# A change to a kernel

A Trainium2 kernel in raw Bass. Each change is traced through the code before it is run; then its result is given, and at the end why.

## The inputs

The reference program's inputs, by name, type and shape:

~~~text
L0_attn_x: float32 [8, 512, 128]
L0_attn_time_maa_x: float32 [1, 1, 128]
L0_attn_time_maa: float32 [4, 1, 1, 128]
L0_attn_time_maa_w1: float32 [128, 128]
L0_attn_time_maa_w2: float32 [4, 128, 32]
L0_attn_time_decay: float32 [1, 1, 128]
L0_attn_time_decay_w1: float32 [64, 128]
L0_attn_time_decay_w2: float32 [128, 64]
L0_attn_time_aaaaa: float32 [1, 1, 128]
L0_attn_time_aaa_w1: float32 [16, 128]
L0_attn_time_aaa_w2: float32 [128, 16]
L0_attn_time_kkk_w1: float32 [16, 128]
L0_attn_time_kkk_w2: float32 [128, 16]
L0_attn_gate_w1: float32 [128, 128]
L0_attn_gate_w2: float32 [128, 128]
L0_attn_time_misc_a: float32 [1, 1, 128]
L0_attn_ma_w1: float32 [16, 128]
L0_attn_ma_w2: float32 [128, 16]
L0_attn_time_misc_k: float32 [1, 1, 128]
L0_attn_mk_w1: float32 [16, 128]
L0_attn_mk_w2: float32 [128, 16]
L0_attn_receptance: float32 [128, 128]
L0_attn_key_w: float32 [128, 128]
L0_attn_value: float32 [128, 128]
L0_attn_output: float32 [128, 128]
L0_attn_ln_w: float32 [128]
L0_attn_ln_b: float32 [128]
L0_attn_time_faaaa: float32 [128]
L0_ffn_Wr: float32 [48, 128]
L0_ffn_W1: float32 [48, 4, 128, 128]
L0_ffn_b1: float32 [48, 4, 128]
L0_ffn_W2: float32 [48, 4, 128, 32]
L0_ffn_b2: float32 [48, 4, 32]
L1_attn_Wq: float32 [256, 128]
L1_attn_Wk: float32 [256, 128]
L1_attn_Wv: float32 [128, 128]
L1_attn_Wo: float32 [128, 128]
L1_ffn_Wg: float32 [128, 8]
L1_ffn_W1: float32 [8, 128, 512]
L1_ffn_b1: float32 [8, 512]
L1_ffn_W2: float32 [8, 512, 128]
L1_ffn_b2: float32 [8, 128]
L2_attn_qkv_w: float32 [128, 384]
L2_attn_qkv_b: float32 [384]
L2_attn_out_w: float32 [128, 128]
L2_attn_out_b: float32 [128]
L2_attn_g_attn: float32 [128]
L2_attn_b_attn: float32 [128]
L2_attn_g1: float32 [128]
L2_attn_b1: float32 [128]
L2_attn_g2: float32 [128]
L2_attn_b2: float32 [128]
L2_attn_w_ctx: float32 [128, 128]
L2_attn_w_x: float32 [128, 128]
L2_attn_b_inl: float32 [128]
L2_attn_ff_w1: float32 [128, 512]
L2_attn_ff_b1: float32 [512]
L2_attn_ff_w2: float32 [512, 128]
L2_attn_ff_b2: float32 [128]
L2_ffn_w1_w: float32 [512, 128]
L2_ffn_w1_s: float32 [512]
L2_ffn_w2_w: float32 [512, 128]
L2_ffn_w2_s: float32 [512]
L2_ffn_h1_w: float32 [512, 512]
L2_ffn_h1_s: float32 [512]
L2_ffn_h2_w: float32 [512, 512]
L2_ffn_h2_s: float32 [512]
L2_ffn_w3_w: float32 [128, 512]
L2_ffn_w3_s: float32 [128]
L3_attn_W_in: float32 [128, 812]
L3_attn_W_out: float32 [256, 128]
L3_attn_dt_bias: float32 [4]
L3_attn_B_bias: float32 [4, 128]
L3_attn_C_bias: float32 [4, 128]
L3_attn_B_norm_w: float32 [128]
L3_attn_C_norm_w: float32 [128]
L3_attn_D: float32 [4]
L3_ffn_Wq: float32 [128, 128]
L3_ffn_Wk: float32 [128, 128]
L3_ffn_Wv: float32 [128, 128]
L3_ffn_Wo: float32 [128, 128]
L3_ffn_Wff: float32 [128, 128]
~~~

## The kernel

This version passes the check below. Parts that the changes do not touch are left out, as marked.

~~~python
from contextlib import ExitStack
import numpy as np
import concourse.bass as bass
from concourse import mybir
F32 = mybir.dt.float32
BF16 = mybir.dt.bfloat16
U32 = mybir.dt.uint32
I32 = mybir.dt.int32
ALU = mybir.AluOpType
ACT = mybir.ActivationFunctionType
AX = mybir.AxisListType
B, T, C = 8, 512, 128
NT = B * T
NB = T // 128
# ... lines 15 to 17 left out
def sems(nc, ctx, tag, names, lanes=1):
    made = {n: [nc.alloc_semaphore(f"{tag}_{n}{a}") for a in range(lanes)] for n in names.split()}
    ctx.callback(clear, nc, [s for lane in made.values() for s in lane])
# ... lines 21 to 29 left out
        ps = ctx.enter_context(nc.psum_tensor(f"n{layer}_ps", [128, 2 * L, T], F32))
# ... lines 31 to 81 left out
def rwkv_pre_phase(nc, K):
    XN, cst, W, Qd = K["XN"], K["cst"], K["w0"], K["Qd"]
    KK, EW, BB, KV, VV, RR, BON, GG = range(8)
    with ExitStack() as ctx:
        S = sems(nc, ctx, "rp", "diff xxx mixps mix delta xf lowps lowr low hips hev kksq z "
                 "lateps a ma mk nrm az ez lz w ew wm km f1 f2 k2 kn rn kkn b vps v k3 rk bonps q stored", LANES)
        ps = ctx.enter_context(nc.psum_tensor("rp_ps", [128, LANES, 4, T], F32))
# ... lines 89 to 177 left out
        def _(pe):
            with pe.Fori(0, IT) as i:
# ... lines 180 to 214 left out
                for a in range(LANES):
                    pe.wait_ge(S["a"][a], i + 1)
                    pe.matmul(ps[:, a, 0, :], W("value"), xf[:, a, 3, :],
# ... lines 218 to 268 left out
def scan_and_experts_phase(nc, K):
# ... lines 270 to 272 left out
    H, N = 16, 8
# ... lines 274 to 279 left out
    with ExitStack() as ctx:
        S = sems(nc, ctx, "rs", "loaded vk steps yprod y stored", LANES)
# ... lines 282 to 296 left out
        before = ctx.enter_context(nc.sbuf_tensor("rs_before", [128, N, N], F32))
        outer = ctx.enter_context(nc.sbuf_tensor("rs_outer", [128, N, N], F32))
        X = sems(nc, ctx, "ex", "w xg idx fetched tps xgt hps h yps y added", EL)
# ... lines 300 to 313 left out
        def load(sp, i, a):
            for q in range(6):
                sp.dma_start(land[:, a, q], Qh[q, :, :, bass.ds((i * LANES + a) * CH, CH)]).then_inc(S["loaded"][a], 16)
# ... lines 317 to 331 left out
        def _(g):
            def pairs(i, a):
                g.wait_ge(S["loaded"][a], 96 * (i + 1))
# ... lines 335 to 341 left out
            def products(i, a, first):
                g.wait_ge(Q["beta"][1 - a], i + a)
                kk, b, b_last = land[:, a, KK], land[:, a, BB], land[:, 1 - a, BB, :, CH - 1:CH]
                if first:
# ... lines 346 to 448 left out
        def _(v):
# ... lines 450 to 454 left out
            with v.Fori(0, IT) as i:
                for a in range(LANES):
                    v.wait_ge(S["vk"][a], i + 1)
                    v.wait_ge(Q["beta"][a], i + 1)
                    v.wait_ge(S["loaded"][a], 96 * (i + 1))
# ... lines 460 to 520 left out
def rwkv_out_phase(nc, K):
# ... lines 522 to 525 left out
    with ExitStack() as ctx:
        S = sems(nc, ctx, "ro", "loaded mean cent sq var std rstd yn ynb yb o sps s", L)
        ps = ctx.enter_context(nc.psum_tensor("ro_ps", [128, L, 2, T], F32))
# ... lines 529 to 532 left out
        def _(sp):
            with sp.Fori(0, IT) as i:
                for a in range(L):
                    sp.wait_ge(S["sps"][a], i)
                    sp.dma_start(y[:, a, 0, :], Yv[i * L + a]).then_inc(S["loaded"][a], 16)
                    sp.dma_start(y[:, a, 1:3, :], Qd[6:8, i * L + a].rearrange("q c t -> c q t")).then_inc(S["loaded"][a], 16)
        @block.tensor
        def _(pe):
            with pe.Fori(0, IT) as i:
                for a in range(L):
                    pe.wait_ge(S["loaded"][a], 32 * (i + 1))
# ... lines 544 to 586 left out
def route_phase(nc, K):
# ... lines 588 to 590 left out
    with ExitStack() as ctx:
# ... lines 592 to 595 left out
        xs = ctx.enter_context(nc.sbuf_tensor("rt_xs", [128, 2, T], F32))
# ... lines 597 to 659 left out
def choice_phase(nc, K):
    cst, IDX, WGT, best, at = K["cst"], K["IDX"], K["WGT"], K["BEST"], K["AT"]
    H = K["LOG"].shape[0]
    half = lambda a: slice(64 * a, 64 * a + E)
    with ExitStack() as ctx:
        P = sems(nc, ctx, "ch", "atf turned side flipped at2 val first diff gated rows neg e rsum w cols idx")
# ... lines 666 to 672 left out
        first = ctx.enter_context(nc.sbuf_tensor("ch_first", [128, E], F32))
# ... lines 674 to 696 left out
        def _(v):
# ... lines 698 to 701 left out
            v.tensor_tensor(first[:], t[:, 0, half(0)], fps[:, 0, :], ALU.is_ge).then_inc(P["first"], 1)
# ... lines 703 to 706 left out
            v.wait_ge(P["first"], 1)
            v.wait_ge(P["diff"], 1)
            v.tensor_tensor(diff[:], diff[:], first[:], ALU.mult).then_inc(P["gated"], 1)
# ... lines 710 to 719 left out
def collect_phase(nc, K):
    GX, cst, Acc = K["GX"], K["cst"], K["Acc"]
    Av = Acc.rearrange("(b j p) c -> b p j c", p=128, j=NB)
    with ExitStack() as ctx:
        S = sems(nc, ctx, "co", "loaded tps g", LANES)
# ... lines 725 to 728 left out
        def _(sp):
            with sp.Fori(0, B // LANES) as i:
                for a in range(LANES):
                    sp.wait_ge(S["tps"][a], i)
                    sp.dma_start(acc[:, a], Av[i * LANES + a]).then_inc(S["loaded"][a], 16)
        @block.tensor
        def _(pe):
            with pe.Fori(0, B // LANES) as i:
                for a in range(LANES):
                    pe.wait_ge(S["loaded"][a], 16 * (i + 1))
# ... lines 739 to 750 left out
def choose_phase(nc, K):
# ... lines 752 to 754 left out
    with ExitStack() as ctx:
        S = sems(nc, ctx, "ch", "logps score", LANES)
# ... lines 757 to 769 left out
        def _(pe):
            with pe.Fori(0, IT) as i:
                for a in range(LANES):
                    pe.wait_ge(S["score"][a], i)
# ... lines 774 to 782 left out
        def _(act):
            with act.Fori(0, IT) as i:
                for a in range(LANES):
                    act.wait_ge(S["logps"][a], i + 1)
                    act.activation(rows[:, bass.ds((i * LANES + a) * T, T)], lps[0:E1, a, :],
                                   ACT.Sigmoid).then_inc(S["score"][a], 1)
        @block.sync
        def _(sp):
            for a in range(LANES):
                sp.wait_ge(S["score"][a], IT)
# ... lines 793 to 835 left out
def ffn1_phase(nc, K):
    XN, GX, W, Gd = K["XN"], K["GX"], K["w1"], K["Gd"]
    F = 4
    with ExitStack() as ctx:
        S = sems(nc, ctx, "f1", "gates used x")
        H = sems(nc, ctx, "f1h", "ps act yps t", E1)
# ... lines 842 to 849 left out
        loaded = sems(nc, ctx, "f1l", "loaded")["loaded"]
        block = ctx.enter_context(nc.Block())
        @block.sync
        def _(sp):
            sp.dma_start(w1[:], K["A"]["f1_w1"].rearrange("e d f -> d e f")).then_inc(loaded, 16)
            sp.dma_start(w2[:], K["A"]["f1_w2"].rearrange("e (f p) c -> p e f c", p=128)).then_inc(loaded, 16)
# ... lines 856 to 861 left out
        def _(pe):
            pe.wait_ge(loaded, 32)
# ... lines 864 to 913 left out
def inertia_phase(nc, K):
# ... lines 915 to 918 left out
    with ExitStack() as ctx:
# ... lines 920 to 922 left out
        R = sems(nc, ctx, "inr", "pre u t v xs", L)
        HF = sems(nc, ctx, "inf", "ps h used", L)
        ps = ctx.enter_context(nc.psum_tensor("in_ps", [128, L, 2, T], F32))
# ... lines 926 to 932 left out
        def _(pe):
            with pe.Fori(0, IT) as i:
# ... lines 935 to 941 left out
                for k in range(ITERS):
                    for a in range(L):
                        if k:
                            pe.wait_ge(R["u"][a], i * ITERS + k)
                            pe.wait_ge(R["v"][a], i * ITERS + k)
                            pe.matmul(ps[:, a, 0, :], step_x[:], vel[:, a, :], start=False,
                                      stop=(k == ITERS - 1), skip_group_check=True).then_inc(R["pre"][a], 1)
# ... lines 949 to 953 left out
                        pe.matmul(ps[:, a, 0, :], W("w_x"), xs[:, a, :], start=False, stop=False,
                                  skip_group_check=True).then_inc(R["pre"][a], 1)
# ... lines 956 to 976 left out
        def _(act):
            with act.Fori(0, IT) as i:
# ... lines 979 to 987 left out
                for k in range(ITERS):
                    for a in range(L):
                        act.wait_ge(R["pre"][a], i * ITERS + k + 1)
                        act.wait_ge(R["v"][a], i * ITERS + k)
                        act.activation(u[:, a, :], ps[:, a, 0, :], ACT.Tanh, bias=W("b_inl")).then_inc(R["u"][a], 1)
# ... lines 993 to 1011 left out
        def _(v):
# ... lines 1013 to 1023 left out
            with v.Fori(0, IT) as i:
# ... lines 1025 to 1031 left out
                for k in range(ITERS):
                    for a in range(L):
                        if k:
                            v.wait_ge(R["xs"][a], i * ITERS + k)
                        else:
                            v.wait_ge(S["n"][a], i + 1)
                        v.scalar_tensor_tensor(out=tmp[:, a, :], in0=vel[:, a, :], scalar=0.9, in1=xs[:, a, :],
                                               op0=ALU.mult, op1=ALU.subtract).then_inc(R["t"][a], 1)
                    for a in range(L):
                        v.wait_ge(R["t"][a], i * ITERS + k + 1)
                        v.wait_ge(R["u"][a], i * ITERS + k + 1)
                        if k:
                            v.wait_ge(R["pre"][a], i * ITERS + k + 1)
                        v.tensor_tensor(vel[:, a, :], tmp[:, a, :], u[:, a, :], ALU.add).then_inc(R["v"][a], 1)
                        v.wait_ge(R["v"][a], i * ITERS + k + 1)
                        v.scalar_tensor_tensor(out=xs[:, a, :], in0=vel[:, a, :], scalar=0.01, in1=xs[:, a, :],
                                               op0=ALU.mult, op1=ALU.add).then_inc(R["xs"][a], 1)
                for a in range(L):
                    v.wait_ge(R["xs"][a], i * ITERS + ITERS)
# ... lines 1051 to 1058 left out
TERMS = ((0, 0), (0, 1), (1, 0), (0, 2), (2, 0), (1, 1))
def split_phase(nc, K, tag, src, wq, wk, wv, tiles, dim, bias=None, qscale=1.0):
    X, VA, Pd = K[src], K["VA"], K["Pd"]
    H = 16
    D = VA.shape[-1] - 1
    N = 2 * tiles
    with ExitStack() as ctx:
        S = sems(nc, ctx, tag, "xs vps v ones")
        U = [sems(nc, ctx, f"{tag}{a}", "ps f hi r1 mid lo stored", N) for a in range(1)][0]
        ps = ctx.enter_context(nc.psum_tensor(tag + "_ps", [128, N, T], F32))
        vps = ctx.enter_context(nc.psum_tensor(tag + "_vps", [128, NB, C], F32))
        xs = ctx.enter_context(nc.sbuf_tensor(tag + "_xs", [128, T], F32))
# ... lines 1071 to 1075 left out
        def _(pe):
            with pe.Fori(0, B) as i:
                for n in range(N):
                    pe.wait_ge(U["f"][n], i)
                    w = (wq if n < tiles else wk)[:, (n % tiles) * 128:(n % tiles + 1) * 128]
                    pe.matmul(ps[:, n, :], w, X[:, bass.ds(i * T, T)], start=True, stop=True).then_inc(U["ps"][n], 1)
# ... lines 1082 to 1087 left out
        def _(act):
            with act.Fori(0, B) as i:
                for n in range(N):
                    act.wait_ge(U["ps"][n], i + 1)
                    act.wait_ge(U["r1"][n], i)
                    act.activation(f[:, n, :], ps[:, n, :], ACT.Identity, scale=qscale if n < tiles else 1.0,
                                   bias=0.0 if bias is None else bias[:, n:n + 1]).then_inc(U["f"][n], 1)
                    act.wait_ge(U["f"][n], i + 1)
                    act.wait_ge(U["stored"][n], 16 * i)
                    act.activation(p[:, n, 0, :], f[:, n, :], ACT.Copy).then_inc(U["hi"][n], 1)
                for n in range(N):
                    act.wait_ge(U["r1"][n], i + 1)
                    act.activation(p[:, n, 1, :], r[:, n, :], ACT.Copy).then_inc(U["mid"][n], 1)
        @block.vector
        def _(v):
            v.memset(VA[:], 1.0).then_inc(S["ones"], 1)
            v.wait_ge(S["ones"], 1)
            with v.Fori(0, B) as i:
                v.wait_ge(S["vps"], i)
                v.tensor_copy(xs[:], X[:, bass.ds(i * T, T)]).then_inc(S["xs"], 1)
                for n in range(N):
                    v.wait_ge(U["hi"][n], i + 1)
                    v.wait_ge(U["lo"][n], i)
                    v.tensor_tensor(r[:, n, :], f[:, n, :], p[:, n, 0, :], ALU.subtract).then_inc(U["r1"][n], 1)
                v.wait_ge(S["vps"], i + 1)
                out = VA[:, bass.ds(i * NB, NB), :, 0:D]
# ... lines 1114 to 1116 left out
                else:
                    v.tensor_tensor(out, got, K["w2"]("v_b_row").rearrange("p (h d) -> p h d", h=H).unsqueeze(
                        1).to_broadcast([128, NB, H, D]), ALU.add).then_inc(S["v"], 1)
                for n in range(N):
                    v.wait_ge(U["mid"][n], i + 1)
                    v.tensor_tensor(p[:, n, 2, :], r[:, n, :], p[:, n, 1, :], ALU.subtract).then_inc(U["lo"][n], 1)
        @block.sync
        def _(sp):
            with sp.Fori(0, B) as i:
                for n in range(N):
                    sp.wait_ge(U["lo"][n], i + 1)
                    sp.dma_start(Pd[i, n // tiles, :, (n % tiles) * 128:(n % tiles + 1) * 128].rearrange("c r t -> r c t"),
                                 p[:, n]).then_inc(U["stored"][n], 16)
            for n in range(N):
                sp.wait_ge(U["stored"][n], 16 * B)
def load_stacks(sp, Pd, row, first, n, qs, ks, loaded, D):
    for at, (pq, pk) in enumerate(TERMS):
        for side, part, dst in ((0, pq, qs), (1, pk, ks)):
            src = Pd[row, side, part, first * D:(first + n) * D]
            sp.dma_start(dst[at * D:(at + 1) * D], src.rearrange("(h d) t -> d h t", d=D)).then_inc(loaded, 16)
GROUPS, GH = 4, 4
def open_bank(pe, K, bank):
    pe.matmul(bank, K["zero"][:, 0:128], K["zero"][:], start=True, stop=False, skip_group_check=True)
def causal_phase(nc, K, tag, dst, D, softmax):
    VA, Pd, cst, out = K["VA"], K["Pd"], K["cst"], K[dst]
    H, DV = GROUPS * GH, 8
    R = len(TERMS) * D + (2 if softmax else 0)
    LOADS = 16 * (2 * len(TERMS) + (1 if softmax else 0))
    SC = (float(1 / np.sqrt(D)),) if softmax else (0.25 * 0.5 ** 0.5,)
    with ExitStack() as ctx:
        S = sems(nc, ctx, tag, "ones den num dsb rec y")
        G = sems(nc, ctx, tag + "g", "loaded out va", GROUPS)
        HD = sems(nc, ctx, tag + "h", "score power masked av", H)
        ps = ctx.enter_context(nc.psum_tensor(tag + "_ps", [128, 2, 3 * T], F32))
        O = ctx.enter_context(nc.psum_tensor(tag + "_o", [128, 2, T], F32))
        qs = ctx.enter_context(nc.sbuf_tensor(tag + "_qs", [R, GROUPS, GH, T], BF16))
        ks = ctx.enter_context(nc.sbuf_tensor(tag + "_ks", [R, GROUPS, GH, T], BF16))
        va = ctx.enter_context(nc.sbuf_tensor(tag + "_va", [128, NB, H, DV + 1], F32))
        vc = ctx.enter_context(nc.sbuf_tensor(tag + "_vc", [128, NB, H, DV], F32))
        pw = ctx.enter_context(nc.sbuf_tensor(tag + "_pw", [128, 2, 3, T], F32))
        osb = ctx.enter_context(nc.sbuf_tensor(tag + "_osb", [128, GROUPS, T], F32))
# ... lines 1158 to 1161 left out
        def _(sp):
            if softmax:
                sp.wait_ge(S["ones"], 1)
            with sp.Fori(0, B) as i:
                for g in range(GROUPS):
                    sp.wait_ge(HD["score"][GH * g + GH - 1], i)
                    load_stacks(sp, Pd, i, g * GH, GH, qs[:, g], ks[:, g], G["loaded"][g], D)
                    if softmax:
                        sp.dma_start(qs[R - 2:R, g], K["Md"][i, :, g * GH:(g + 1) * GH]).then_inc(G["loaded"][g], 16)
        @block.tensor
        def _(pe):
            def scores(i, h):
                g = h // GH
                if h % GH == 0:
                    pe.wait_ge(G["loaded"][g], LOADS * (i + 1))
# ... lines 1177 to 1180 left out
                for jk in range(NB):
                    at, n = KEYS_AT[jk], T - 128 * jk
                    k, q = ks[:, g, h % GH, jk * 128:(jk + 1) * 128], qs[:, g, h % GH, jk * 128:T]
# ... lines 1184 to 1191 left out
                last.then_inc(HD["score"][h], 1)
            def values(i, h):
                g = h // GH
                if h % GH == 0:
                    if g >= 2:
                        pe.wait_ge(G["out"][g - 2], i + 1)
# ... lines 1198 to 1200 left out
                pe.wait_ge(G["va"][g], i + 1)
# ... lines 1202 to 1208 left out
            def turn(i, last):
                for h in range(H):
                    if h + 1 < H:
                        scores(i, h + 1)
                    elif not last:
                        scores(i + 1, 0)
                    values(i, h)
                for g in range(GROUPS):
                    pe.wait_ge(G["out"][g], i + 1)
                if not softmax:
                    pe.matmul(O[:, 0, :], cst("ones")[0:1, :], cst("halfcount"), start=True, stop=False)
                for g in range(GROUPS):
                    last = pe.matmul(O[:, 0, :], cst("close_den")[:, g * 128:(g + 1) * 128], osb[:, g, :],
                                     start=(softmax and g == 0), stop=(g == GROUPS - 1))
                last.then_inc(S["den"], 1)
                for g in range(GROUPS):
                    last = pe.matmul(O[:, 1, :], cst("close")[:, g * 128:(g + 1) * 128], osb[:, g, :],
                                     start=(g == 0), stop=(softmax and g == GROUPS - 1), skip_group_check=True)
                if not softmax:
                    for jk in range(NB):
                        last = pe.matmul(O[:, 1, jk * 128:T], vc[:, jk].rearrange("p h d -> p (h d)"), cst("halfwide")[:, 0:T - 128 * jk],
                                         start=False, stop=(jk == NB - 1), skip_group_check=True)
                last.then_inc(S["num"], 1)
            scores(0, 0)
            with pe.Fori(0, B - 1) as i:
                turn(i, False)
            turn(B - 1, True)
        @block.scalar
        def _(act):
            with act.Fori(0, B) as i:
                for h in range(H):
                    act.wait_ge(HD["score"][h], i + 1)
# ... lines 1241 to 1248 left out
        def _(gp):
            with gp.Fori(0, B) as i:
                for g in range(GROUPS):
# ... lines 1252 to 1257 left out
                    gp.tensor_copy(va[:, :, g * GH:(g + 1) * GH, :],
                                   VA[:, bass.ds(i * NB, NB), g * GH:(g + 1) * GH, :]).then_inc(G["va"][g], 1)
        @block.vector
        def _(v):
            if softmax:
                v.memset(ks[:], 1.0).then_inc(S["ones"], 1)
            with v.Fori(0, B) as i:
                def evacuate(g):
                    v.wait_ge(HD["av"][GH * g + GH - 1], i + 1)
                    v.wait_ge(S["num"], i)
                    v.tensor_copy(osb[:, g, :], O[:, g % 2, :]).then_inc(G["out"][g], 1)
                for h in range(H):
# ... lines 1270 to 1275 left out
                    if h % GH == 1 and h > GH:
                        evacuate(h // GH - 1)
                evacuate(GROUPS - 1)
# ... lines 1279 to 1286 left out
def maxima_and_mlp_phase(nc, K):
# ... lines 1288 to 1290 left out
    Pd, Md, cst, cb = K["Pd"], K["Md"], K["cst"], K["cb"]
    H, D = GROUPS * GH, 8
    R = len(TERMS) * D
    LOADS = 16 * 2 * len(TERMS)
    with ExitStack() as ctx:
        S = sems(nc, ctx, "mx", "tps hi mid stored")
        G = sems(nc, ctx, "mxg", "loaded", GROUPS)["loaded"]
# ... lines 1298 to 1300 left out
        ps = ctx.enter_context(nc.psum_tensor("mx_ps", [128, 3 * T], F32))
# ... lines 1302 to 1306 left out
        qs = ctx.enter_context(nc.sbuf_tensor("mx_qs", [R, GROUPS, GH, T], BF16))
        ks = ctx.enter_context(nc.sbuf_tensor("mx_ks", [R, GROUPS, GH, T], BF16))
# ... lines 1309 to 1312 left out
        def _(sp):
            with sp.Fori(0, B) as i:
                for g in range(GROUPS):
                    sp.wait_ge(HD["far"][GH * g + GH - 1], i)
                    load_stacks(sp, Pd, i, g * GH, GH, qs[:, g], ks[:, g], G[g], D)
        @block.tensor
        def _(pe):
# ... lines 1320 to 1350 left out
            with pe.Fori(0, B) as i:
                for h in range(H):
                    g = h // GH
                    if h % GH == 0:
                        pe.wait_ge(G[g], LOADS * (i + 1))
# ... lines 1356 to 1359 left out
                    for jq in range(NB):
                        at, n = QUERIES_AT[jq], 128 * (jq + 1)
                        q, k = qs[:, g, h % GH, jq * 128:(jq + 1) * 128], ks[:, g, h % GH, :]
                        if jq:
                            pe.matmul(ps[:, at:at + n - 128], q, k[:, 0:n - 128], start=True, stop=True)
                        pe.matmul(ps[:, at + n - 128:at + n], cb("identb"), cb("neg_down"),
                                  start=True, stop=False)
                        last = pe.matmul(ps[:, at + n - 128:at + n], q, k[:, n - 128:n],
                                         start=False, stop=True)
                    last.then_inc(HD["far"][h], 1)
                    layers(i, h)
                layers(i, H)
                pe.wait_ge(HD["top"][H - 1], i + 1)
                pe.wait_ge(S["mid"], i)
                for j in range(NB):
                    last = pe.transpose(tps[:, j * 128:(j + 1) * 128], mx[:, j, :], cst("ident"))
                last.then_inc(S["tps"], 1)
                for step in range(H + 1, STEPS):
                    layers(i, step)
        @block.vector
        def _(v):
            with v.Fori(0, B) as i:
                v.wait_ge(S["tps"], i)
                for h in range(H):
                    v.wait_ge(HD["far"][h], i + 1)
                    for jq in range(NB):
                        at = QUERIES_AT[jq]
                        last = v.tensor_reduce(mx[:, jq, h:h + 1], ps[:, at:at + 128 * (jq + 1)], AX.X,
                                               ALU.max, negate=True)
                    last.then_inc(HD["top"][h], 1)
                    if h < F:
                        f = h
                        v.wait_ge(L[1]["ps"][f], i + 1)
                        v.wait_ge(L[0]["sb"][f], i + 1)
                        v.wait_ge(L[2]["ps"][F - 1], i)
                        v.scalar_tensor_tensor(out=h0[:, f, :], in0=mps[:, 2 * f % F + 1, :], scalar=W("s2")[:, f:f + 1],
                                               in1=h1[:, f, :], op0=ALU.mult, op1=ALU.mult).then_inc(L[1]["sb"][f], 1)
                v.wait_ge(S["tps"], i + 1)
                v.wait_ge(S["stored"], 16 * i)
                v.tensor_copy(parts[:, 0, :], tps[:]).then_inc(S["hi"], 1)
                v.wait_ge(S["hi"], i + 1)
                v.tensor_tensor(parts[:, 1, :], tps[:], parts[:, 0, :], ALU.subtract).then_inc(S["mid"], 1)
                v.wait_ge(M["ops"], i + 1)
                v.tensor_scalar(GX[:, bass.ds(i * T, T)], mps[:, 0, :], W("s3"), None, ALU.mult).then_inc(M["out"], 1)
        @block.scalar
        def _(act):
            with act.Fori(0, B) as i:
                for f in range(F):
                    act.wait_ge(L[0]["ps"][f], i + 1)
                    act.wait_ge(L[3]["ps"][F - 1], i)
                    act.activation(h1[:, f, :], mps[:, 2 * f % F, :], ACT.Silu,
                                   scale=W("s1")[:, f:f + 1]).then_inc(L[0]["sb"][f], 1)
                for n, dst, sc in ((2, h1, "sh1"), (3, h2, "sh2")):
                    for f in range(F):
                        act.wait_ge(L[n]["ps"][f], i + 1)
                        if n == 3:
                            act.wait_ge(M["ops"], i)
                        act.activation(dst[:, f, :], mps[:, f, :], ACT.Gelu,
                                       scale=W(sc)[:, f:f + 1]).then_inc(L[n]["sb"][f], 1)
                act.wait_ge(S["mid"], i + 1)
                act.dma_start(Md[i].rearrange("n h t -> h n t"), parts[:]).then_inc(S["stored"], 16)
            act.wait_ge(S["stored"], 16 * B)
def project_phase(nc, K, tag, name, w, bias=0.0):
    X = K[name]
    L = 4
    with ExitStack() as ctx:
        S = sems(nc, ctx, tag, "ps out", L)
        ps = ctx.enter_context(nc.psum_tensor(tag + "_ps", [128, L, T], F32))
        block = ctx.enter_context(nc.Block())
        @block.tensor
        def _(pe):
            with pe.Fori(0, B // L) as i:
                for a in range(L):
                    pe.wait_ge(S["out"][a], i)
                    pe.matmul(ps[:, a, :], w, X[:, bass.ds((i * L + a) * T, T)],
                              start=True, stop=True).then_inc(S["ps"][a], 1)
        @block.scalar
        def _(act):
            with act.Fori(0, B // L) as i:
                for a in range(L):
                    act.wait_ge(S["ps"][a], i + 1)
                    act.activation(X[:, bass.ds((i * L + a) * T, T)], ps[:, a, :], ACT.Identity,
                                   bias=bias).then_inc(S["out"][a], 1)
def column_attention_phase(nc, K):
# ... lines 1444 to 1452 stand in the diff
        G = sems(nc, ctx, "cag", "loaded out", GROUPS)
        U = sems(nc, ctx, "cau", "score top exp", NB)
        V = sems(nc, ctx, "cav", "value", BUF * NB)
        HD = sems(nc, ctx, "cah", "rz vz", H)
# ... lines 1457 to 1464 stand in the diff
        vs = ctx.enter_context(nc.sbuf_tensor("ca_vs", [128, BUF, NB, D], F32))
        osb = ctx.enter_context(nc.sbuf_tensor("ca_osb", [128, GROUPS, T], F32))
# ... lines 1467 to 1484 stand in the diff
                    if h % GH == 0:
                        if g >= 2:
                            pe.wait_ge(G["out"][g - 2], i + 1)
                        else:
                            pe.wait_ge(G["out"][g + 2], i)
                        open_bank(pe, K, O[:, g % 2, :])
                    pe.wait_ge(HD["vz"][h], i + 1)
                last = h % GH == GH - 1 and jk == NB - 1
                pe.matmul(O[32 * (h % GH):32 * (h % GH) + D, g % 2, :], vs[:, h % BUF, jk, :],
                          pw[:, h % BUF, jk, :], start=False, stop=last, skip_group_check=True
                          ).then_inc(V["value"][h % BUF * NB + jk], 1)
            def close(i):
                for g in range(GROUPS):
                    pe.wait_ge(G["out"][g], i + 1)
                    last = pe.matmul(nps[:], cst("close")[:, g * 128:(g + 1) * 128], osb[:, g, :],
# ... lines 1500 to 1515 stand in the diff
            for h in range(AHEAD):
                for jk in range(NB):
                    score(0, h, jk)
            turn(0, True, False)
            with pe.Fori(1, B - 1) as i:
                turn(i, False, False)
            turn(B - 1, False, True)
            pe.wait_ge(S["y"], B - 1)
            close(B - 1)
        @block.scalar
        def _(act):
            with act.Fori(0, B) as i:
                for h in range(H):
                    for jk in range(NB):
                        act.wait_ge(V["value"][h % BUF * NB + jk], i * (H // BUF) + h // BUF)
                        act.wait_ge(U["top"][jk], i * H + h + 1)
                        act.activation(pw[:, h % BUF, jk, :], ps[:, jk, :], ACT.Exp,
                                       bias=mx[:, h, jk:jk + 1], accum_out=z[:, h, jk:jk + 1]).then_inc(U["exp"][jk], 1)
        @block.vector
        def _(v):
            def weigh(i, h):
                v.wait_ge(U["exp"][NB - 1], i * H + h + 1)
                v.reciprocal(z[:, h, :], z[:, h, :]).then_inc(HD["rz"][h], 1)
                v.wait_ge(HD["rz"][h], i + 1)
                v.wait_ge(V["value"][h % BUF * NB + NB - 1], i * (H // BUF) + h // BUF)
                v.tensor_tensor(vs[:, h % BUF], VA[:, bass.ds(i * NB, NB), h, 0:D],
                                z[:, h, :].unsqueeze(2).to_broadcast([128, NB, D]), ALU.mult).then_inc(HD["vz"][h], 1)
            def evacuate(i, g):
                h = GH * g + GH - 1
                v.wait_ge(V["value"][h % BUF * NB + NB - 1], i * (H // BUF) + h // BUF + 1)
                v.wait_ge(S["num"], i)
                v.tensor_copy(osb[:, g, :], O[:, g % 2, :]).then_inc(G["out"][g], 1)
            def close(i):
                v.wait_ge(S["num"], i + 1)
                v.tensor_copy(GX[:, bass.ds(i * T, T)], nps[:]).then_inc(S["y"], 1)
            def turn(i, first):
                for h in range(H):
                    for jk in range(NB):
                        v.wait_ge(U["score"][jk], i * H + h + 1)
                        v.tensor_reduce(mx[:, h, jk:jk + 1], ps[:, jk, :], AX.X,
                                        ALU.max, negate=True).then_inc(U["top"][jk], 1)
                        if h and jk == 1:
                            weigh(i, h - 1)
# ... lines 1559 to 1570 stand in the diff
    GX, cst, W = K["GX"], K["cst"], K["w3"]
    L = 4
    IT = B // L
    with ExitStack() as ctx:
        S = sems(nc, ctx, "lg", "z z1 sq ss std rs n w w1 sq2 ss2 std2 rs2 n2 out", L)
        ps = ctx.enter_context(nc.psum_tensor("lg_ps", [128, L, 2, T], F32))
        z = ctx.enter_context(nc.sbuf_tensor("lg_z", [128, L, T], F32))
        sq = ctx.enter_context(nc.sbuf_tensor("lg_sq", [128, L, T], F32))
        block = ctx.enter_context(nc.Block())
        def row(i, a):
            return bass.ds((i * L + a) * T, T)
        @block.tensor
        def _(pe):
            with pe.Fori(0, IT) as i:
                for a in range(L):
                    pe.wait_ge(S["z1"][a], i)
                    pe.matmul(ps[:, a, 0, :], W("wo"), GX[:, row(i, a)], start=True, stop=True).then_inc(S["z"][a], 1)
                for a in range(L):
                    pe.wait_ge(S["sq"][a], i + 1)
                    pe.wait_ge(S["std"][a], i)
                    pe.matmul(ps[:, a, 1, :], cst("ones"), sq[:, a, :], start=True, stop=True).then_inc(S["ss"][a], 1)
                for a in range(L):
                    pe.wait_ge(S["n"][a], i + 1)
                    pe.wait_ge(S["w1"][a], i)
                    pe.matmul(ps[:, a, 0, :], W("wff"), z[:, a, :], start=True, stop=True).then_inc(S["w"][a], 1)
                for a in range(L):
                    pe.wait_ge(S["sq2"][a], i + 1)
                    pe.wait_ge(S["std2"][a], i)
                    pe.matmul(ps[:, a, 1, :], cst("ones"), sq[:, a, :], start=True, stop=True).then_inc(S["ss2"][a], 1)
        @block.scalar
        def _(act):
            with act.Fori(0, IT) as i:
                for tag, src in (("", "z1"), ("2", "w1")):
                    for a in range(L):
                        act.wait_ge(S[src][a], i + 1)
                        act.activation(sq[:, a, :], z[:, a, :], ACT.Square).then_inc(S["sq" + tag][a], 1)
                    for a in range(L):
                        act.wait_ge(S["ss" + tag][a], i + 1)
                        act.activation(sq[:, a, :], ps[:, a, 1, :], ACT.Ln,
                                       bias=cst("tiny")).then_inc(S["std" + tag][a], 1)
                    for a in range(L):
                        act.wait_ge(S["std" + tag][a], i + 1)
                        act.activation(sq[:, a, :], sq[:, a, :], ACT.Exp, scale=-0.5).then_inc(S["rs" + tag][a], 1)
                for a in range(L):
                    act.wait_ge(S["n2"][a], i + 1)
                    act.activation(GX[:, row(i, a)], z[:, a, :], ACT.Gelu).then_inc(S["out"][a], 1)
        @block.vector
        def _(v):
            with v.Fori(0, IT) as i:
                for tag, src, dst, nd in (("", "z", "z1", "n"), ("2", "w", "w1", "n2")):
                    for a in range(L):
                        v.wait_ge(S[src][a], i + 1)
                        if not tag:
                            v.wait_ge(S["out"][a], i)
                        v.tensor_copy(z[:, a, :], ps[:, a, 0, :]).then_inc(S[dst][a], 1)
                    for a in range(L):
                        v.wait_ge(S["rs" + tag][a], i + 1)
                        v.tensor_tensor(z[:, a, :], z[:, a, :], sq[:, a, :], ALU.mult).then_inc(S[nd][a], 1)
def ssm_rows_phase(nc, K):
    XN, cst, W, Rd, COL = K["XN"], K["cst"], K["w3a"], K["Rd"], K["COL"]
    HB = B * 4
    with ExitStack() as ctx:
        S = sems(nc, ctx, "sr", "ps z az ez lz sp a1 adt ell sub gam bd beta cps col stored sp2")
        ps = ctx.enter_context(nc.psum_tensor("sr_ps", [HB, 3, T], F32))
        cps = ctx.enter_context(nc.psum_tensor("sr_cps", [128, 3, NB, HB], F32))
        z = ctx.enter_context(nc.sbuf_tensor("sr_z", [HB, 2, T], F32))
        e = ctx.enter_context(nc.sbuf_tensor("sr_e", [HB, 2, T], F32))
        q = ctx.enter_context(nc.sbuf_tensor("sr_q", [HB, 6, T], F32))
        block = ctx.enter_context(nc.Block())
        @block.tensor
        def _(pe):
            for n in range(3):
                for b in range(B):
                    last = pe.matmul(ps[:, n, :], W("rows")[:, (n * B + b) * HB:(n * B + b + 1) * HB],
                                     XN[:, b * T:(b + 1) * T], start=(b == 0), stop=(b == B - 1))
            last.then_inc(S["ps"], 1)
            pe.wait_ge(S["ell"], 1)
            pe.wait_ge(S["gam"], 1)
            pe.wait_ge(S["bd"], 1)
            for n in range(3):
# ... lines 1651 to 1694 left out
def ssm_phase(nc, K):
    XN, SX, cst, W, Rd, COL = K["XN"], K["SX"], K["cst"], K["w3a"], K["Rd"], K["COL"]
    H = 4
# ... lines 1698 to 1700 left out
    with ExitStack() as ctx:
# ... lines 1702 to 1704 left out
        ps = ctx.enter_context(nc.psum_tensor("ss_ps", [128, 8, T], F32))
# ... lines 1706 to 1725 left out
        def _(pe):
# ... lines 1727 to 1734 left out
            def turn(i, first):
# ... lines 1736 to 1742 left out
                if not first:
# ... lines 1744 to 1801 left out
            turn(0, True)
            with pe.Fori(1, B) as i:
                turn(i, False)
            out(B - 1)
        @block.scalar
        def _(act):
# ... lines 1808 to 1813 left out
            def turn(i, first):
                act.wait_ge(S["bcps"], i + 1)
                act.wait_ge(S["norm"], i)
                act.activation(sq[:], ps[:, 0:2, :], ACT.Square).then_inc(S["sq"], 1)
                act.wait_ge(S["ang"], i + 1)
                act.wait_ge(S["th"], i)
                act.activation(ang[:], ps[:, 2, :], ACT.Copy).then_inc(S["angsb"], 1)
                if not first:
                    finish(i - 1)
                act.wait_ge(S["ms"], i + 1)
                act.activation(sq[:], ps[:, 5:7, :], ACT.Ln, bias=cst("eps")).then_inc(S["std"], 1)
                act.wait_ge(S["std"], i + 1)
                act.activation(sq[:], sq[:], ACT.Exp, scale=-0.5).then_inc(S["rs"], 1)
                act.wait_ge(S["clamp"], i + 1)
                act.activation(th[:, 2, :], th[:, 0, :], ACT.Sin).then_inc(S["sin"], 1)
                act.activation(th[:, 1, :], th[:, 0, :], ACT.Abs).then_inc(S["abs"], 1)
                act.wait_ge(S["abs"], i + 1)
                act.activation(th[:, 1, :], th[:, 1, :], ACT.Sin, scale=-1.0, bias=cst("halfpi")).then_inc(S["cos"], 1)
                act.wait_ge(S["pj2"], i + 1)
                act.wait_ge(HD["y"][H - 1], i)
                act.activation(xt[:].rearrange("p j f -> p (j f)"), ps[:, 5:7, :].rearrange("p n t -> p (n t)"),
                               ACT.Copy).then_inc(S["xt"], 1)
                def biased(h):
                    if h:
                        act.wait_ge(HD["t2"][h - 1], i + 1)
                    for n in range(2):
                        last = act.activation(tb[:, n, :], bc[:, n, :], ACT.Identity,
                                              bias=W("bc_b")[:, n * H + h:n * H + h + 1])
                    last.then_inc(HD["b0"][h], 1)
                act.wait_ge(S["norm"], i + 1)
                biased(0)
                gate(i, 0)
                gate(i, 1)
                for h in range(H):
                    if h + 1 < H:
                        biased(h + 1)
                    act.wait_ge(HD["dd"][h], i + 1)
                    for g, n in ((0, T), (1, T), (2, 256)):
                        last = act.activation(dec[:, h % 2, g, 0:n], dec[:, h % 2, g, 0:n], ACT.Exp)
                    last.then_inc(HD["dec"][h], 1)
            turn(0, True)
            with act.Fori(1, B) as i:
                turn(i, False)
# ... lines 1857 to 1978 left out
def w0_parts(I):
    L = lambda n: I["L0_attn_" + n]
    return {
# ... lines 1982 to 1985 left out
        "key_w": L("key_w").T, "value": L("value").T, "output": L("output").T,
# ... lines 1987 to 2027 left out
def w3a_parts(I):
# ... lines 2029 to 2038 left out
    return {
# ... lines 2040 to 2046 left out
        "d_row": np.broadcast_to(np.repeat(L("D"), 64), (128, 256)),
# ... lines 2048 to 2055 left out
def closing(first, n):
    out = np.zeros((128, GROUPS, 128), np.float32)
    for g in range(GROUPS):
        for h in range(GH):
            for d in range(8):
                out[32 * h + first + (d if n > 1 else 0), g, 8 * (g * GH + h) + d] = 1
    return out.reshape(128, GROUPS * 128)
# ... lines 2063 to 2106 left out
def update_phase(nc, K, layer, out=None):
    X, SX, GX = K["X"], K["SX"], K["GX"]
    PARTS = 4
    N = NT // PARTS
# ... lines 2111 to 2134 left out
def load_phase(nc, tag, pairs):
    with ExitStack() as ctx:
        loaded = sems(nc, ctx, "ld" + tag, "loaded")["loaded"]
        block = ctx.enter_context(nc.Block())
        @block.sync
        def _(sp):
            for dst, src in pairs:
                sp.dma_start(dst, src).then_inc(loaded, 16)
            sp.wait_ge(loaded, 16 * len(pairs))
# ... lines 2144 to 2153 left out
def network(nc, A, out, places):
    with ExitStack() as ctx:
# ... lines 2156 to 2169 left out
        first = [weights(ctx, "cst"), (K["X"][:], A["x"])]
        with ExitStack() as layer:
            load_phase(nc, "0", first + [weights(layer, "w0")])
# ... lines 2173 to 2193 left out
        with ExitStack() as layer:
# ... lines 2195 to 2197 left out
            K["Pd"] = K["Pd1"]
# ... lines 2199 to 2207 left out
        with ExitStack() as layer:
# ... lines 2209 to 2220 left out
            scratch("Pd", [B, 2, 3, C, T], BF16)
# ... lines 2222 to 2243 left out
def kernel(**inputs):
# ... lines 2245 to 2262 left out
    A = {n: nc.dram_tensor(n, a.shape, _mybir.dt.from_np(a.dtype), kind="ExternalInput").ap()
# ... lines 2264 to 2268 left out
~~~

## The check

Each version is built for the chip and then run in the instruction-level simulator with its race detector on. The run must end, and the outputs must be finite and agree with the reference within bounds. A version can fail by a data race, a semaphore race, a deadlock, NaN or inf, wrong values, a read of memory that it has not written, or a refusal by the build. The simulator fills memory that was never written with NaN and refuses most reads of bytes that still belong to an earlier tile.

## Change 1, to the kernel above

~~~diff
--- before.py
+++ after.py
@@ -1444,9 +1444,9 @@
     GX, VA, Pd, cst = K["GX"], K["VA"], K["Pd"], K["cst"]
     H, D = GROUPS * GH, 8
     R = len(TERMS) * D
-    AHEAD = 3
-    BUF = 4
-    CLOSE = 2
+    AHEAD = 5
+    BUF = 8
+    CLOSE = 0
     LOADS = 16 * 2 * len(TERMS)
     with ExitStack() as ctx:
         S = sems(nc, ctx, "ca", "num y")
@@ -1457,8 +1457,8 @@
         ps = ctx.enter_context(nc.psum_tensor("ca_ps", [128, NB, T], F32))
         O = ctx.enter_context(nc.psum_tensor("ca_o", [128, 2, T], F32))
         nps = ctx.enter_context(nc.psum_tensor("ca_num", [128, T], F32))
-        qs = ctx.enter_context(nc.sbuf_tensor("ca_qs", [R, GROUPS, GH, T], BF16))
-        ks = ctx.enter_context(nc.sbuf_tensor("ca_ks", [R, GROUPS, GH, T], BF16))
+        qs = ctx.enter_context(nc.sbuf_tensor("ca_qs", [R, 2, GH, T], BF16))
+        ks = ctx.enter_context(nc.sbuf_tensor("ca_ks", [R, 2, GH, T], BF16))
         pw = ctx.enter_context(nc.sbuf_tensor("ca_pw", [128, BUF, NB, T], F32))
         mx = ctx.enter_context(nc.sbuf_tensor("ca_mx", [128, H, NB], F32))
         z = ctx.enter_context(nc.sbuf_tensor("ca_z", [128, H, NB], F32))
@@ -1467,18 +1467,22 @@
         block = ctx.enter_context(nc.Block())
         @block.sync
         def _(sp):
-            with sp.Fori(0, B) as i:
+            def turn(i, first):
                 for g in range(GROUPS):
-                    sp.wait_ge(G["out"][g], i)
-                    load_stacks(sp, Pd, i, g * GH, GH, qs[:, g], ks[:, g], G["loaded"][g], D)
+                    if g >= 2 or not first:
+                        sp.wait_ge(U["score"][NB - 1], i * H + GH * (g - 1))
+                    load_stacks(sp, Pd, i, g * GH, GH, qs[:, g % 2], ks[:, g % 2], G["loaded"][g], D)
+            turn(0, True)
+            with sp.Fori(1, B) as i:
+                turn(i, False)
         @block.tensor
         def _(pe):
             def score(i, h, jk):
                 if h % GH == 0 and jk == 0:
                     pe.wait_ge(G["loaded"][h // GH], LOADS * (i + 1))
                 pe.wait_ge(U["exp"][jk], i * H + h)
-                pe.matmul(ps[:, jk, :], ks[:, h // GH, h % GH, jk * 128:(jk + 1) * 128],
-                          qs[:, h // GH, h % GH, :], start=True, stop=True).then_inc(U["score"][jk], 1)
+                pe.matmul(ps[:, jk, :], ks[:, h // GH % 2, h % GH, jk * 128:(jk + 1) * 128],
+                          qs[:, h // GH % 2, h % GH, :], start=True, stop=True).then_inc(U["score"][jk], 1)
             def value(i, h, jk):
                 g = h // GH
                 if jk == 0:
@@ -1500,16 +1504,16 @@
                                      start=(g == 0), stop=(g == GROUPS - 1))
                 last.then_inc(S["num"], 1)
             def turn(i, first, last):
-                for h in range(0, H, 2):
-                    for p in range(2 * NB):
+                for h in range(0, H, GH):
+                    for p in range(GH * NB):
                         ahead, jk = h + AHEAD + p // NB, p % NB
                         if ahead < H:
                             score(i, ahead, jk)
                         elif not last:
                             score(i + 1, ahead - H, jk)
-                        if p % 2:
-                            value(i, h, p // 2)
-                            value(i, h + 1, p // 2)
+                        if p % GH == GH - 1:
+                            for a in range(GH):
+                                value(i, h + a, p // GH)
                     if h == CLOSE and not first:
                         pe.wait_ge(S["y"], i - 1)
                         close(i - 1)
@@ -1559,12 +1563,13 @@
                     g = (h - AHEAD - 1) // GH
                     if (h - AHEAD) % GH == 0 and (h > AHEAD or not first):
                         evacuate(i if g >= 0 else i - 1, g % GROUPS)
-                    if h == CLOSE + AHEAD + 1 and not first:
+                    if h == CLOSE + AHEAD + GH and not first:
                         close(i - 1)
                 weigh(i, H - 1)
             turn(0, True)
             with v.Fori(1, B) as i:
                 turn(i, False)
+            evacuate(B - 1, GROUPS - 2)
             evacuate(B - 1, GROUPS - 1)
             close(B - 1)
 def l2_gelu_phase(nc, K):
~~~

### Trace

1. The hunks in order.
- Constants: `AHEAD` 3→5, `BUF` 4→8, `CLOSE` 2→0. This moves `pw`, `vs`, the `V["value"]` lanes (16→32) and every `h % BUF`, `h // BUF` and `H // BUF`.
- `qs`, `ks`: four group slots become two.
- Sync queue: the wait on `G["out"][g]` is replaced by one on `U["score"][3]`. The destination becomes slot `g % 2`, and the first turn is peeled.
- `score`: reads slot `h // GH % 2`.
- PE `turn`: blocks of four heads, 16 scores each, with four values after each fourth score.
- Vector: `close` moves to `h == CLOSE + AHEAD + GH` = 9, and the tail gains `evacuate(B - 1, GROUPS - 2)`.

2. Space. `qs` and `ks` each go from 16·512·2 = 16384 B to 8192 B per partition, which frees 16 KiB. `pw` goes from 4·4·512·4 = 32 KiB to 64 KiB. `vs` goes from 512 to 1024 B. The net growth is 16.5 KiB, and the phase then holds 16 + 64 + 0.25 + 0.25 + 1 + 8 = 89.5 KiB. The persistent tensors are allocated in omitted lines, so the total cannot be formed. PSUM is unchanged: 4 + 2 + 1 = 7 banks. Semaphores: 2 + 8 + 12 + 32 + 32 = 86. `causal_phase` uses 6 + 12 + 64 = 82, so the count is ordinary here.

3. Which scores does each block issue? `ahead = h + 5 + p // 4`. Block 0 gives heads 5–8, block 4 gives 9–12, block 8 gives 13–15 and then head 0 of the next turn, and block 12 gives 1–4 of the next turn. The prologue gives 0–4. The next turn starts at 5, so each head is scored once, and in order. `U["exp"][jk] >= i*H + h` counts correctly. In the last turn `elif not last` drops heads 16–20.

4. Can a load overwrite `qs`/`ks` that is still being read? Slot `g % 2` last held group g-2, whose last head is 4(g-1)-1. The wait is `i * H + GH * (g - 1)` on `U["score"][NB - 1]`.
- g=0, i=1: 12, which is heads 0–11 of turn 0, so group 2 is finished.
- g=1, i=1: 16, so group 3 is finished.
- g=2, i=0: 4. g=3, i=0: 8. Both are right.
- In the first turn g=0 and g=1 find unused slots.
Lane 3 is the last `jk` of each head. The Trainium skill's TensorE page says that MATMULs complete in program order, so lane 3 also covers the reads of lanes 0–2. The overwrite is ordered.

5. Can load increments of two turns mix in `G["loaded"][g]`? Load (i+1, g) is issued only after the last score of group g+2 counted from turn i, and PE passed `LOADS * (i + 1)` on that lane before scoring group g. All twelve earlier DMAs had landed by then. Every turn's loads are also awaited by PE, the last turn's included, so none is in flight when the semaphores are cleared.

6. Can the loads deadlock PE? Score (i+1, 0) comes in block 8. Its load needs score (i, 11), issued in block 4. Score (i+1, 4) comes at the end of block 12. Its load needs score (i, 15), from block 8. Score (i, 8) ends block 0, and its load needs score (i, 3), from the preceding block 12. Score (i, 12) ends block 4, and its load needs score (i, 7), from block 0. Each requirement lies before its use.

7. `pw` reuse. ACT writes slot `h % 8` after `V["value"][h % 8 * 4 + jk] >= 2*i + h // 8`. Head 8 at i=0 waits for 1, which is value (0, jk). Head 0 at i=1 waits for 2, which is heads 0 and 8. Is the producer issued in time? Exp 8 needs values of head 0, issued in block 0, and its first dependent score is head 9 in block 4. Scores 5–8 in block 0 need only exps 4–7. At i=0 these wait for 0; later they wait for values 12–15 of the previous block. No cycle arises.

8. `vs` and `vz`. Value (h+3, 0) is issued after score h+5, and needs `weigh(h+3)`, which Vector runs at head h+4 after `jk == 1`. For block 0 that needs score 4, issued earlier. For block 12 it needs `weigh(i, 15)` at the end of Vector's turn, which needs nothing issued after score 15 from block 8. `weigh(8)` at head 9 waits for value (0, 3) from block 0, and score 9 comes later than that. `weigh(i, 0)` waits for value (i-1, 8, 3) from block 8, and is reached only after score (i, 1) in block 12. Both are satisfied.
For `z`, ACT rewrites `z[:, h]` only after a value wait; PE reached that value behind its wait on the former `vz[h]`. The rewrite is ordered.

9. Evacuations. `(h - 5) % 4 == 0` selects 1, 5, 9, 13. Head 1: g = -5//4 = -2, giving group 2 of turn i-1. Head 5: g = -1, giving group 3 of i-1. Head 9: group 0. Head 13: group 1. The first turn skips 1 and 5. After turn 7, groups 0 and 1 are evacuated, and the tail now does both 2 and 3. With the single former tail call group 2 would have been missed, so the added line is needed and sufficient.

10. `O` banks. Block 0 opens `O[0]` behind `out[2] >= i`, supplied at Vector head 1, whose score came in the preceding block 12. Block 4 opens `O[1]` behind `out[3] >= i`, supplied at head 5, scored in block 0. Block 8 needs `out[0] >= i + 1`, supplied at head 9, scored in block 4. Block 12 needs `out[1] >= i + 1`, supplied at head 13, scored in block 8. Each is supplied from scores already issued.
Does an evacuation see all four heads? It waits for `(i*2 + h//8 + 1)` on head 4g+3, lane 3. With `for a in range(GH)` that is the last matmul of the group, so in-order completion covers heads a=0..2. The open bank is evacuated while PE writes the other bank, so no collision arises.

11. Does interleaving four heads damage accumulation? `open_bank` issues one start over 128 partitions. The values are `start=False` at partitions 0, 32, 64, 96, in separate quadrants. No second start hits that bank before evacuation, and `stop` falls on a=3, jk=3, still last. The sums stand.

12. Closing. Block heads are 0, 4, 8, 12, so `h == CLOSE` = 0 is hit once, after block 0. It needs `out[3] >= i`, from Vector head 5, whose score is in block 0. It also needs `y >= i - 1`, from head 9 of the previous Vector turn. Vector's evacuation at head 9 waits for `num >= i`, which the block 0 close gives before score 9 is issued. `close(i-1)` follows it. The evacuations at heads 1 and 5 wait for `num >= i - 1`, given one turn earlier. Thus `osb` is rewritten only after the close that reads it. For turn 7, PE waits for `y >= 7`, met by `close(6)` at head 9. The tail evacuates 2 and 3, PE closes, and Vector's `close(7)` waits for `num >= 8`. It ends.

13. Forecast. No ordering or counting fault was found. The riskiest new access is the DMA into two-slot `qs`/`ks`, closed by `sp.wait_ge(U["score"][NB - 1], i * H + GH * (g - 1))`. The residual risk is the 16.5 KiB SBUF growth against a total that the omitted lines hide. The version should pass.

Verdict before the run: it passes the check (chance of passing: 90 in 100).

### Result

The version passed the check.

## Why change 1 passed

A near version deadlocked:

~~~text
DeadlockException: Deadlock detected!
simulate(): machine quiescent with 32 timeline(s) still parked — deadlock:
  core 0 I-10331: parked on SemWait { wait: SyncWait { sync_type: semaphore, id: 118, ant_name: Some("cau_exp0"), wait_mode: sem_ge_reg, wait_value: None, wait_reg: Some("PE_tmp_10328") }, receive_overhead_ns: 29 }
  core 0 I-10853: parked on SemWait { wait: SyncWait { sync_type: semaphore, id: 114, ant_name: Some("cau_top0"), wait_mode: sem_ge_reg, wait_value: None, wait_reg: Some("Activation_tmp_10850") }, receive_overhead_ns: 8 }
[cut]
~~~

From that version to this one:

~~~diff
--- before.py
+++ after.py
@@ -1447,5 +1447,5 @@
     AHEAD = 5
     BUF = 8
-    CLOSE = 4
+    CLOSE = 0
     LOADS = 16 * 2 * len(TERMS)
     with ExitStack() as ctx:
@@ -1564,5 +1564,5 @@
                     if (h - AHEAD) % GH == 0 and (h > AHEAD or not first):
                         evacuate(i if g >= 0 else i - 1, g % GROUPS)
-                    if h == CLOSE + AHEAD + 1 and not first:
+                    if h == CLOSE + AHEAD + GH and not first:
                         close(i - 1)
                 weigh(i, H - 1)
~~~

The tightest place is the close of the previous batch. In a repeated turn Vector runs `evacuate(i, 0)` after the maxima of head 9, and it stops there at `v.wait_ge(S["num"], i)`. The increment to i comes from PE's `close(i - 1)`. In this version `h == CLOSE` with `CLOSE = 0` puts that close after block 0, which issues scores 5 to 8. It needs `G["out"][3]` at i, which Vector gives at head 5. Nothing it needs lies beyond score 8.

The near version had `CLOSE = 4`, so the close stood after block 4, behind scores 9 to 12. Score 11 on lane 0 waits for the exponential of head 10. That waits for the maximum of head 10, and Vector is held after head 9 on `num`. The message shows waits on `cau_exp0` and `cau_top0`, with the registers `PE_tmp_10328` and `Activation_tmp_10850`. Vector's wait is cut, so `num` is the likely third side.

Vector's `h == CLOSE + AHEAD + GH` gives head 9. With `CLOSE = 0` the old `+ 1` would give head 6 and hold the maximum of head 7, which score 8 needs before PE can close (not run). The rule, that each queue's wait must be met by work not behind it, comes from the code and the message.

On a chip. No chip run of this version is shown, and a pass in the simulator leaves that open.

The trace in hindsight. Step 12 decided it: it puts the increment of `num` to i in block 0, "before score 9 is issued", and so gives the condition that the near version broke. It did not follow what a later close would do. Step 13 names the DMA into the two-slot `qs`/`ks` as the riskiest access; that is safe by the counts of step 4, but the near run shows that the close was the tight place. Steps 2 and 13 left the SBUF total open, because the persistent tensors stand in left-out lines; the pass settles that the 16.5 KiB growth fits the build.

To carry over. When a matmul queue is regrouped into larger blocks with more look-ahead, check for each wait of the consuming engine that the releasing instruction is issued before any score that needs the consumer to get past that wait.
